# A change to a kernel

A Trainium2 kernel in raw Bass. Each change is traced through the code before it is run; then its result is given, and at the end why.

## The inputs

The reference program's inputs, by name, type and shape:

~~~text
x: float32 [4, 256, 256]
ctx_1024: float32 [4, 4096, 256]
mask_BxS2_bk0: bool [4, 4096]
L0_xattn_Wq_w: float32 [1024, 256]
L0_xattn_Wq_b: float32 [1024]
L0_xattn_out_w: float32 [256, 1024]
L0_xattn_out_b: float32 [256]
L0_attn_pos: float32 [511, 1, 256]
L0_attn_in_proj_weight: float32 [768, 256]
L0_attn_in_proj_bias: float32 [768]
L0_attn_pos_proj_weight: float32 [256, 256]
L0_attn_pos_proj_bias: float32 [256]
L0_attn_out_proj_weight: float32 [256, 256]
L0_attn_out_proj_bias: float32 [256]
L0_attn_r_w_bias: float32 [16, 16]
L0_attn_r_r_bias: float32 [16, 16]
L0_ffn_g_shared: float32 [256]
L0_ffn_W1_s: float32 [2, 256, 1024]
L0_ffn_b1_s: float32 [2, 1024]
L0_ffn_W2_s: float32 [2, 1024, 256]
L0_ffn_b2_s: float32 [2, 256]
L0_ffn_g_routed: float32 [256]
L0_ffn_W1_r: float32 [8, 256, 1024]
L0_ffn_b1_r: float32 [8, 1024]
L0_ffn_W2_r: float32 [8, 1024, 256]
L0_ffn_b2_r: float32 [8, 256]
L0_ffn_centroids: float32 [256, 8]
L1_xattn_Wq: float32 [256, 256]
L1_xattn_bq: float32 [256]
L1_xattn_Wkv: float32 [256, 512]
L1_xattn_bkv: float32 [512]
L1_xattn_Wo: float32 [256, 256]
L1_xattn_bo: float32 [256]
L1_attn_Wq: float32 [256, 256]
L1_attn_bq: float32 [256]
L1_attn_Wk: float32 [256, 256]
L1_attn_bk: float32 [256]
L1_attn_Wv: float32 [256, 256]
L1_attn_bv: float32 [256]
L1_attn_Wo: float32 [256, 256]
L1_attn_bo: float32 [256]
L1_attn_W1: float32 [256, 1024]
L1_attn_b1: float32 [1024]
L1_attn_W2: float32 [1024, 256]
L1_attn_b2: float32 [256]
L1_attn_g1: float32 [256]
L1_attn_beta1: float32 [256]
L1_attn_g2: float32 [256]
L1_attn_beta2: float32 [256]
L1_ffn_Wq: float32 [256, 256]
L1_ffn_bq: float32 [256]
L1_ffn_Wk: float32 [256, 256]
L1_ffn_bk: float32 [256]
L1_ffn_Wv: float32 [256, 256]
L1_ffn_bv: float32 [256]
L1_ffn_Wo: float32 [256, 256]
L1_ffn_bo: float32 [256]
L1_ffn_g1: float32 [256]
L1_ffn_be1: float32 [256]
L1_ffn_g2: float32 [256]
L1_ffn_be2: float32 [256]
L1_ffn_Wg: float32 [256, 8]
L1_ffn_bg: float32 [8]
L1_ffn_We: float32 [8, 256, 256]
L1_ffn_bexp: float32 [8, 256]
~~~

## The kernel

This version passes the check below. Parts that the changes do not touch are left out, as marked.

~~~python
from contextlib import ExitStack
import numpy as np
import concourse.bass as bass
from concourse import mybir
F32 = mybir.dt.float32
F16 = mybir.dt.float16
U8 = mybir.dt.uint8
U32 = mybir.dt.uint32
ALU = mybir.AluOpType
ACT = mybir.ActivationFunctionType
X_AXIS = mybir.AxisListType.X
P = 128
B, S, D, S2 = 4, 256, 256, 4096
T = B * S // P
KT = D // P
NTOK = B * S
H, HD = 16, 16
H0, DH0 = 16, 64
W0 = H0 * DH0
R0 = 2 * B - 1
HID = 1024
HM = HID // P
ER, ES = 8, 2
LN_EPS = 1e-5
RMS_EPS = float(np.finfo(np.float32).eps)
SCALE = float(HD) ** -0.5
GH = 4
NG = B * H // GH
CH = S2 // P
KB = 1024
NKB = S2 // KB
MASKED, UNMASK_ROW = -60000.0, 16384.0
R_MASK, R_MAX = 64, 65
SENTINEL = -5.0
HV = HD + 1
COLS = ["L0_xattn_Wq_b:8", "L0_attn_pos_proj_bias:2", "bq0:2", "L0_attn_r_r_bias:2", "L0_ffn_g_shared:2",
# ... lines 37 to 39 left out
ROWS = ["L0_xattn_out_b:256", "L0_attn_r_w_bias:256",
# ... lines 41 to 43 left out
def offsets(names):
    at, out = 0, {}
    for n in names:
        name, width = n.split(":")
        out[name] = (at, int(width))
        at += int(width)
    return out, at
COL_AT, NCOLS = offsets(COLS)
ROW_AT, NROWS = offsets(ROWS)
def build(nc, a, out, stop=99):
    with ExitStack() as top:
        def sem(name):
            return top.enter_context(nc.semaphore(name))
        def sb(name, shape, dt=F32, scope=top):
            return scope.enter_context(nc.sbuf_tensor(name, shape, dt))
        def dram(name, shape, dt):
            return nc.dram_tensor(name, shape, dt, kind="Internal").ap()
# ... lines 61 to 63 left out
        mask_scr = dram("mask_scr", [NG, S2], F16)
# ... lines 65 to 89 left out
        def col(name, i):
            at = COL_AT[name][0] + i
            return cols[:, at:at + 1]
        def row(name, lo=0, hi=None, parts=slice(0, P)):
            at, n = ROW_AT[name]
            return rows[parts, at + lo:at + (n if hi is None else hi)]
        psum = [top.enter_context(nc.psum_tensor(f"bank{i}", [P, 512], F32)) for i in range(4)]
        pair = [top.enter_context(nc.psum_tensor(f"pair{i}", [P, 1024], F32)) for i in range(2)]
# ... lines 98 to 114 left out
        s_x = sem("residual_updated")
# ... lines 116 to 123 left out
            def __init__(self, tiles=T):
                self.root, self.tiles = counted["norms"], counted["normed"]
                counted["norms"] += 1
                counted["normed"] += tiles
            def wait(self, eng, n):
                eng.wait_ge(s_nt, self.tiles + n)
        class Turn:
            def __init__(self, src, dests):
                self.src, self.dests = src, dests
                self.mm, self.ev = counted["turned"], counted["copied"]
                counted["turned"] += 4
                counted["copied"] += 4 * len(dests)
        class Steps:
            def __init__(self, eng, s):
                self.eng, self.s, self.n, self.base = eng, s, 0, 0
            def link(self, ins):
                ins.then_inc(self.s, 1)
                self.n += 1
            def settle(self):
                self.eng.wait_ge(self.s, self.base + self.n)
        def dve_rstd(dve, st, nm):
            dve.wait_ge(s_dev, nm.root + 1)
            st.link(dve.reciprocal(rstd[:, :], deviation[:, :]))
            st.settle()
            st.link(dve.tensor_tensor(rtmp[:, :], rstd[:, :], rstd[:, :], ALU.mult))
            st.settle()
            st.link(dve.tensor_tensor(rtmp[:, :], rtmp[:, :], var_eps[:, :], ALU.mult))
            st.settle()
            st.link(dve.tensor_scalar(rtmp[:, :], rtmp[:, :], -0.5, 1.5, ALU.mult, ALU.add))
            st.settle()
            st.link(dve.tensor_tensor(rstd[:, :], rstd[:, :], rtmp[:, :], ALU.mult))
            st.settle()
        def dve_norm(dve, st, nm, src, dst):
            for t in range(T):
                st.link(dve.bn_stats(stats[:, t, :], src[:, t, :]))
            st.settle()
            for t in range(T):
                st.link(dve.bn_aggr(meanvar[:, t, :], stats[:, t, :]))
            st.settle()
            dve.tensor_scalar(var_eps[:, :], meanvar[:, :, 1], LN_EPS, None, ALU.add).then_inc(s_var, 1)
            dve.wait_ge(s_var, nm.root + 1)
            dve_rstd(dve, st, nm)
            for t in range(T):
                dve.tensor_scalar(dst[:, t, :], src[:, t, :], meanvar[:, t, 0:1], rstd[:, t:t + 1],
                                  ALU.subtract, ALU.mult).then_inc(s_nt, 1)
            nm.wait(dve, T)
        def act_dev(act, nm):
            act.wait_ge(s_var, nm.root + 1)
            act.activation(deviation[:, :], var_eps[:, :], ACT.Sqrt).then_inc(s_dev, 1)
        def pe_turn(pe, tr, ready):
            for half in range(2):
                ready(half)
                for k in range(KT):
                    job = 2 * half + k
                    if job >= 2:
                        pe.wait_ge(s_tev, tr.ev + len(tr.dests) * (job - 1))
                    for j in range(4):
                        last = pe.transpose(bank[job % 2][:, j * P:(j + 1) * P],
                                            tr.src[:, 4 * half + j, k * P:(k + 1) * P], ident[:, :])
                    last.then_inc(s_tmm, 1)
# ... lines 184 to 197 left out
        def turned(eng, tr, half=1):
            eng.wait_ge(s_tev, tr.ev + len(tr.dests) * 2 * (half + 1))
        class Gemm:
            def __init__(self, name, lhs, w, residual=None):
                self.lhs, self.w, self.kt, self.banks = lhs, w, KT, (2, 3)
                self.mm = sem(f"{name}_product")
                self.ev = sem(f"{name}_taken") if residual is None else s_x
                self.base = 0 if residual is None else residual * T
        def pe_gemm(pe, g, tr):
            n = g.w.shape[2]
            for t in range(T):
                if t % 4 == 0:
                    turned(pe, tr, t // 4)
                if t >= len(g.banks):
                    pe.wait_ge(g.ev, g.base + t - len(g.banks) + 1)
                for k in range(g.kt):
                    last = pe.matmul(bank[g.banks[t % len(g.banks)]][:, 0:n], g.lhs[:, k, t * P:(t + 1) * P],
                                     g.w[:, k, :], start=(k == 0), stop=(k == g.kt - 1))
                last.then_inc(g.mm, 1)
        def gemm_out(g, t):
            return bank[g.banks[t % len(g.banks)]][:, 0:g.w.shape[2]]
        with ExitStack() as sc:
            CB = 8
            NCB = S2 // P // CB
            NBUF = 3
# ... lines 223 to 255 left out
        with ExitStack() as sc:
# ... lines 257 to 272 left out
            VC = CH // 4
# ... lines 274 to 334 left out
        NP_ = 4
# ... lines 336 to 352 left out
        turn3 = Turn(u, [(xT, None, None)])
        s_qx = sem("cross_q_product")
        s_qxh = sem("cross_q_high")
        s_qxl = sem("cross_q_low")
        s_qst = sem("cross_q_stored")
        s_init4 = sem("stack_rows_set")
        s_kq = [sem(f"group_loaded{i}") for i in range(2)]
        s_vl = [sem(f"group_values_loaded{i}") for i in range(2)]
        s_s1 = sem("scores_first_pass")
        s_mx = sem("partial_maxima")
        s_mxa = sem("group_maxima")
        s_mT = sem("maxima_transposed")
        s_mp = sem("maxima_parts")
        s_mrow = sem("maxima_rows_stored")
        s_s2 = sem("scores_second_pass")
        s_exp = sem("weights")
        s_pv = sem("weighted_values")
        s_oc = sem("weighted_values_copied")
# ... lines 371 to 377 left out
            def __init__(self, name, each):
                self.s, self.each = sem("self_" + name), each
        signals = {
            "fproj": Counted("qk_product", 8), "fhi": Counted("high_parts", 0),
            "flo": Counted("low_parts", 8),
            "fst": Counted("parts_stored", 64), "qk_loaded": Counted("stacks_loaded", 512),
            "rows_set": Counted("constant_rows_set", 3), "vproj": Counted("v_product", T),
            "vtaken": Counted("v_copied", T), "s1": Counted("scores_first_pass", B * H),
# ... lines 386 to 391 left out
        class SelfAttention:
            def __init__(self, turn, scope):
                i = f"self{turn}_"
                self.turn = turn
                self.hi = sb(i + "hi", [P, KT, NTOK], F16, scope)
                self.lo = sb(i + "lo", [P, KT, NTOK], F16, scope)
                self.k = sb(i + "k", [P, B * H, S], F16, scope)
                self.q = sb(i + "q", [P, B * H, S], F16, scope)
                self.v = sb(i + "v", [P, T, H, HV], F32, scope)
            def wait(self, eng, what, n):
                eng.wait_ge(signals[what].s, self.turn * signals[what].each + n)
# ... lines 403 to 446 left out
        s_wee = sem("expert6_accumulated")
        block = top.enter_context(nc.Block())
        N_START = 5
        ctx_blocks = [(b, c) for b in range(B) for c in range(NCB)]
        NPB = S2 // 512
        proj_blocks = [(b, c) for b in range(B) for c in range(NPB)]
        K_PER_STEP = 3
        FIRST_STEP = 8
        S1N = GH * 2 * (S2 // 512)
        GROUP_DMAS = 4 + 1 + 8
        def each_group(eng, body):
            body(0, 0, 1, True, False)
            body(1, 1, 1, False, False)
            with eng.Fori(0, (NG - 4) // 2) as i:
                for par in range(2):
                    body(2 * i + (2 + par), par, i + 2, False, False)
            body(NG - 2, 0, NG // 2, False, False)
            body(NG - 1, 1, NG // 2, False, True)
        def context_stored(eng):
            for i in range(3):
                eng.wait_ge(s_kst[i], 64 * len(range(i, 2 * len(proj_blocks), 3)))
            for i in range(2):
                eng.wait_ge(s_vst[i], 64 * 8)
            eng.wait_ge(s_mst, 16 * (H // GH))
        @block.sync
        def _(sp):
            def store():
                sp.wait_ge(s_x, min(stop, 6) * T)
                sp.dma_start(out.rearrange("b (h p) d -> p (b h) d", p=P), x[:, :, :]).then_inc(s_store, 16)
                sp.wait_ge(s_store, 16)
            sp.dma_start(x[:, :, :], a["x"].rearrange("b (h p) d -> p (b h) d", p=P)).then_inc(s_start, 16)
            sp.dma_start(ident[:, :], a["ident"]).then_inc(s_start, 16)
            sp.dma_start(cols[:, :], a["cols"]).then_inc(s_start, 16)
            sp.dma_start(rows[:, :], a["rows"].to_broadcast([P, NROWS])).then_inc(s_start, 16)
            sp.dma_start(row0[:, :], a["row0"].to_broadcast([P, W0])).then_inc(s_start, 16)
            sp.dma_start(w0q[:, :, :], a["w0qT"].rearrange("(k p) n -> p k n", p=P)).then_inc(s_wa, 16)
            sp.dma_start(w0o[:, :, :], a["w0oT"].rearrange("(k p) n -> p k n", p=P)).then_inc(s_wa, 16)
            sp.wait_ge(s_ones, NBUF)
            for n, (b, c) in enumerate(ctx_blocks):
                if n >= NBUF:
                    sp.wait_ge(s_gram_blk, n - NBUF + 1)
                src = a["ctx"][b].rearrange("(n p c) d -> n p c d", p=P, c=CB)[c]
                sp.dma_start(ctx_sb[n % NBUF][:, :, 0:D], src).then_inc(s_ctx[n % NBUF], 16)
                if n == 2:
                    for dst, name in ((b_in, "w1inT"), (b_q, "w1q"), (b_o, "w1oT"), (b_p, "w1pT"), (b_pos, "posT"),
# ... lines 492 to 530 left out
            sp.dma_start(r_w, a["r_w"].rearrange("w (k p) n -> p w k n", p=P)).then_inc(s_wb, 16)
            sp.wait_ge(s_x, 2 * T)
            context_stored(sp)
            sp.dma_start(cent[:, :, :], a["cent"].rearrange("(k p) n -> p k n", p=P)).then_inc(s_w3, 16)
            sp.dma_start(b2_all[:, :], a["b2_all"]).then_inc(s_w3, 16)
            def expert(n, e, par):
                one = bass.ds(e, 1)
                sp.dma_start(w_1[par][:, :, :], a["w1_all"][one].rearrange("o (k p) n -> (o p) k n", p=P))\
                    .then_inc(s_wexp[par], 16)
                sp.dma_start(w_2[par][:, :, :], a["w2_all"][one].rearrange("o (k p) n -> (o p) k n", p=P))\
                    .then_inc(s_wexp[par], 16)
                sp.dma_start(b_1[par][:, :], a["b1_all"][one].rearrange("o p n -> (o p) n")).then_inc(s_wexp[par], 16)
            expert(0, ER, 0)
            expert(1, ER + 1, 1)
# ... lines 545 to 551 left out
            for k in range(KT):
                sp.wait_ge(s_qxl, 2 * (k + 1))
                for part, src in enumerate((q_hi, q_lo)):
                    for g in range(2):
                        sp.dma_start(q_scr[:, 2 * k + g, part].rearrange("b f q -> f b q"),
                                     src[64 * g:64 * g + 64, k, :].rearrange("f (b q) -> f b q", b=B)).then_inc(s_qst, 16)
            sp.wait_ge(s_qst, 16 * 8)
            sp.wait_ge(s_init4, 6)
            k_g = k_scr.rearrange("b g s f n -> (b g) s f n")
            q_g = q_scr.rearrange("b g s f n -> (b g) s f n")
            def load_group(g, par):
                one = bass.ds(g, 1)
                b_row = mask_scr[one, :].rearrange("o (x n) -> o x n", x=1).to_broadcast([1, GH, S2])
                for r, part in enumerate((0, 0, 1, 1)):
                    sp.dma_start(kst[par][16 * r:16 * r + 16, :, :],
                                 k_g[one, part].rearrange("o (h d) n -> (o d) h n", d=HD)).then_inc(s_kq[par], 16)
                sp.dma_start(kst[par][R_MASK:R_MASK + 1, :, :], b_row).then_inc(s_kq[par], 16)
                for dst in (qa[par], qb[par]):
                    for r, part in enumerate((0, 1, 0, 1)):
                        sp.dma_start(dst[16 * r:16 * r + 16, :, :],
                                     q_g[one, part].rearrange("o (h d) n -> (o d) h n", d=HD)).then_inc(s_kq[par], 16)
                sp.dma_start(vst[par][:, :, :], v_scr[one].rearrange("o p c n -> (o p) c n")).then_inc(s_vl[par], 16)
            def max_rows(par):
                for i in range(3):
                    sp.dma_start(qb[par][R_MAX + i:R_MAX + i + 1, :, :], m_prt[0:2 * GH, i, :]).then_inc(s_mrow, 16)
            load_group(0, 0)
            sp.wait_ge(s_mp, 1)
            max_rows(0)
            def next_group(g, par, turn, first, last):
                if last:
                    return
                if not first:
                    sp.wait_ge(s_pv, g * CH)
                load_group(g + 1, 1 - par)
                sp.wait_ge(s_mp, g + 2)
                max_rows(1 - par)
            each_group(sp, next_group)
            def self_io(sa, scr, tensors):
                for n, what in enumerate(tensors):
                    sa.wait(sp, "flo", 4 * (n + 1))
                    for part, src in enumerate((sa.hi, sa.lo)):
                        sp.dma_start(scr[n, part].rearrange("(k p) q -> p k q", p=P), src[:, :, :]).then_inc(signals["fst"].s, 16)
                    sa.wait(sp, "fst", 32 * (n + 1))
                    if n == 0:
                        sa.wait(sp, "rows_set", 3)
                    order, dst = ((0, 1, 0, 1), sa.q) if what == "q" else ((0, 0, 1, 1), sa.k)
                    for r, part in enumerate(order):
                        for b in range(B):
                            sp.dma_start(dst[16 * r:16 * r + 16, b * H:(b + 1) * H, :],
                                         scr[n, part].rearrange("(h d) (b q) -> b d h q", d=HD, b=B)[b])\
                                .then_inc(signals["qk_loaded"].s, 16)
                sa.wait(sp, "mp", 1)
                for i in range(3):
                    sp.dma_start(sa.q[R_MAX + i:R_MAX + i + 1, :, :], sa_parts[:, i, :]).then_inc(signals["mrow"].s, 16)
            sa_parts = m_prt
            if stop <= 4:
# ... lines 608 to 628 left out
        def _(pe):
            def tiles_ready(nm):
                return lambda half: nm.wait(pe, 4 * (half + 1))
# ... lines 632 to 645 left out
            def gram_of(b):
                if b >= 1:
                    pe.wait_ge(s_grame, 2 * b)
                for c in range(NCB):
                    n = b * NCB + c
                    pe.wait_ge(s_ctx[n % NBUF], 16 * (n // NBUF + 1))
                    for j in range(CB):
                        for m in range(KT):
                            last = pe.matmul(bank[m][:, 0:D + 1], ctx_sb[n % NBUF][:, j, m * P:(m + 1) * P],
                                             ctx_sb[n % NBUF][:, j, :], start=(c == 0 and j == 0),
                                             stop=(c == NCB - 1 and j == CB - 1))
                    last.then_inc(s_gram_blk, 1)
# ... lines 658 to 686 left out
            def logits_of(b):
                pe.wait_ge(s_kv0e, 4 * (b + 1))
                for hf in range(2):
                    t = 2 * b + hf
                    if b >= 1:
                        pe.wait_ge(s_lgs, t - 1)
                    for m in range(W0 // P):
                        last = pe.matmul(pair[hf][:, m * P:(m + 1) * P], q0T[:, m, t * P:(t + 1) * P], kv0[:, m, :],
                                         start=(m % 4 == 0), stop=(m % 4 == 3), skip_group_check=True)
                    last.then_inc(s_lg, 1)
# ... lines 697 to 832 left out
                        pe.wait_ge(s_qxl, job - 1)
                    for k in range(KT):
                        last = pe.matmul(bank[2 + job % 2], wqo_x[:, 0, k, m * P:(m + 1) * P],
                                         xT[:, k, half * 512:(half + 1) * 512], start=(k == 0), stop=(k == KT - 1))
                    last.then_inc(s_qx, 1)
            pe.wait_ge(s_qxl, 4)
            def first_pass(g, par, i):
                h, qt, kb = i // 16, (i // 8) % 2, i % 8
                if not (par is None and i < 2):
                    pe.wait_ge(s_mx, g * S1N + (i - 1))
                par = par or 0
                pe.matmul(bank[i % 2], qa[par][:, h, qt * P:(qt + 1) * P],
                          kst[par][:, h, kb * 512:(kb + 1) * 512], start=True, stop=True).then_inc(s_s1, 1)
            def turn_maxima(g, first):
                pe.wait_ge(s_mxa, g + 1)
                if not first:
                    pe.wait_ge(s_on, g - 1)
                pe.transpose(bank[3][0:2 * GH, 0:P], mx[:, 0:2 * GH], ident[:, :]).then_inc(s_mT, 1)
            def group_ready(g, par, n):
                pe.wait_ge(s_kq[par], n * (16 * GROUP_DMAS))
            def weigh(g, par, c, turn, first):
                pe.wait_ge(s_exp, g * CH + (c + 1))
                if c == 0:
                    pe.wait_ge(s_vl[par], turn * 16)
                    if not first:
                        pe.wait_ge(s_oc, g * GH)
                slot = (par * CH + c) % NP_
                for h in range(GH):
                    last = pe.matmul(bank[2][32 * h:32 * h + HV, 0:S], vst[par][:, c, h * HV:(h + 1) * HV],
                                     pexp[slot][:, h, :], start=(c == 0), stop=(c == CH - 1))
                last.then_inc(s_pv, 1)
            def turn_out(g, par, first):
                pe.wait_ge(s_oc, g * GH + GH)
                if not first:
                    pe.wait_ge(s_on, g)
                for qt in range(2):
                    last = pe.transpose(bank[3][:, 256 + qt * P:256 + (qt + 1) * P], oT[par][:, qt * P:(qt + 1) * P],
                                        ident[:, :])
                last.then_inc(s_oT, 1)
            def weigh_group(g, par, turn, first, last_group):
                pe.wait_ge(s_mrow, g * 48 + 48)
                done = 0
                for c in range(CH):
                    if not (first and c < 2):
                        pe.wait_ge(s_exp, g * CH + (c - 1))
                    for h in range(GH):
                        last = pe.matmul(pair[c % 2][:, h * S:(h + 1) * S], kst[par][:, h, c * P:(c + 1) * P],
                                         qb[par][:, h, :], start=True, stop=True)
                    last.then_inc(s_s2, 1)
                    if c >= 1:
                        weigh(g, par, c - 1, turn, first)
                    if c == 2 and not first:
                        turn_out(g - 1, 1 - par, isinstance(g, int) and g == 1)
                    if not last_group and c >= FIRST_STEP:
                        if c == FIRST_STEP:
                            group_ready(g + 1, 1 - par, turn + par)
                        for i in range(done, min(done + K_PER_STEP, S1N)):
                            first_pass(g + 1, 1 - par, i)
                        done = min(done + K_PER_STEP, S1N)
                        if c == CH - 2:
                            turn_maxima(g + 1, first)
                assert last_group or done == S1N
                weigh(g, par, CH - 1, turn, first)
            group_ready(0, 0, 1)
            for i in range(S1N):
                first_pass(0, None, i)
            turn_maxima(0, True)
            each_group(pe, weigh_group)
            turn_out(NG - 1, 1, False)
            pe_turn(pe, turn3o, lambda half: pe.wait_ge(s_tok3, B))
            pe_gemm(pe, gemm3, turn3o)
            if stop <= 4:
                return
            def self_proj(sa, ws, nprod):
                for n in range(2):
                    for m in range(KT):
                        for half in range(2):
# ... lines 910 to 912 left out
                            for w in range(nprod):
                                for k in range(KT):
                                    last = pe.matmul(bank[4 + w], ws[n * nprod + w][:, k, m * P:(m + 1) * P],
                                                     xT[:, k, half * 512:(half + 1) * 512], start=(k == 0),
                                                     stop=(k == KT - 1))
                            last.then_inc(signals["fproj"].s, 1)
            def self_values(sa, w):
                for t in range(T):
                    if t >= 2:
                        sa.wait(pe, "vtaken", t - 1)
                    for k in range(KT):
                        last = pe.matmul(bank[2 + t % 2][:, 0:D], xT[:, k, t * P:(t + 1) * P], w[:, k, :],
                                         start=(k == 0), stop=(k == KT - 1))
                    last.then_inc(signals["vproj"].s, 1)
            def self_attention(sa):
                sa.wait(pe, "qk_loaded", 16 * 32)
                sa.wait(pe, "rows_set", 3)
                for n in range(B * H):
                    hp, qt = divmod(n, 2)
# ... lines 932 to 941 left out
                def weigh(n):
                    g, c = divmod(n, 2)
                    sa.wait(pe, "exp", n + 1)
                    if c == 0 and g >= 1:
                        sa.wait(pe, "oc", GH * g)
                    if n == 0:
                        sa.wait(pe, "vtaken", T)
                    b, g4 = divmod(g, H // GH)
                    for h in range(GH):
                        last = pe.matmul(bank[2][32 * h:32 * h + HV, 0:S], sa.v[:, 2 * b + c, g4 * GH + h, :],
                                         pexp[n % NP_][:, h, :], start=(c == 0), stop=(c == 1))
                    last.then_inc(signals["pv"].s, 1)
                def turn_out(g):
                    sa.wait(pe, "oc", GH * (g + 1))
                    if g >= 1:
                        sa.wait(pe, "on", g)
                    for qt in range(2):
                        last = pe.transpose(bank[3][:, 256 + qt * P:256 + (qt + 1) * P],
                                            oT[g % 2][:, qt * P:(qt + 1) * P], ident[:, :])
                    last.then_inc(signals["oT"].s, 1)
# ... lines 962 to 1115 left out
            def expert(n, par, first):
                for job in range(2 * HM):
                    half, m = divmod(job, HM)
                    act.wait_ge(s_w1, n * 2 * HM + job + 1)
                    if m == 0 and not first:
                        act.wait_ge(s_w2, (n - 1) * T + 4 * (half + 1))
                    act.activation(hid[:, m, half * 512:(half + 1) * 512], bank[job % 4], ACT.Gelu,
                                   bias=b_1[par][:, m:m + 1]).then_inc(s_gelu, 1)
# ... lines 1124 to 1142 left out
            def exp_group(g, par, turn, first, last):
                for c in range(CH):
                    act.wait_ge(s_s2, g * CH + (c + 1))
                    if not (first and c < NP_):
                        act.wait_ge(s_pv, g * CH + (c - NP_ + 1))
                    slot = (par * CH + c) % NP_
                    act.activation(pexp[slot][:, :, :].rearrange("p h q -> p (h q)"), pair[c % 2][:, :], ACT.Exp,
                                   scale=SCALE).then_inc(s_exp, 1)
# ... lines 1151 to 1154 left out
            def self_exp(sa):
                for n in range(2 * NG):
                    sa.wait(act, "s2", n + 1)
                    if n >= NP_:
                        sa.wait(act, "pv", n - NP_ + 1)
                    act.activation(pexp[n % NP_][:, :, :].rearrange("p h q -> p (h q)"), pair[n % 2][:, :], ACT.Exp,
                                   scale=SCALE).then_inc(signals["exp"].s, 1)
# ... lines 1162 to 1195 left out
        def _(dve):
# ... lines 1197 to 1202 left out
            def bcast(ap, n):
                return ap.to_broadcast(list(ap.shape[:-1]) + [n])
            def per_tile_rows(name, n=T):
                at = ROW_AT[name][0]
                return rows[:, at:at + D].rearrange("p (o d) -> p o d", o=1).to_broadcast([P, n, D])
# ... lines 1208 to 1336 left out
            def add_out(g, dst, src):
                for t in range(T):
                    dve.wait_ge(g.mm, t + 1)
                    dve.tensor_tensor(dst[:, t, :], src[:, t, :], gemm_out(g, t), ALU.add).then_inc(g.ev, 1)
# ... lines 1341 to 1370 left out
            def top_two():
                for t in range(T):
                    st.link(dve.max(top8[:, t, :], score[:, t, 0:ER]))
                st.settle()
                st.link(dve.memset(top8[:, :, 2:8], SENTINEL))
                st.settle()
                for t in range(T):
                    st.link(dve.match_replace(rest[:, t, :], top8[:, t, :], score[:, t, :], 0.0))
                st.settle()
# ... lines 1380 to 1411 left out
            dve.wait_ge(s_acc, (ER + ES) * T)
            for t in range(T):
                dve.tensor_tensor(x[:, t, :], x[:, t, :], tok[:, t, :], ALU.add).then_inc(s_x, 1)
            if stop <= 3:
                return
            dve.wait_ge(s_x, 3 * T)
            dve.memset(kst[0][64:128, :, :], 1.0).then_inc(s_init4, 1)
            dve.memset(kst[1][64:128, :, :], 1.0).then_inc(s_init4, 1)
            for q_ in (*qa, *qb):
                st.link(dve.memset(q_[64:128, :, :], 0.0))
            st.link(dve.memset(oT[0][:, :], 0.0))
            st.link(dve.memset(oT[1][:, :], 0.0))
            st.settle()
            for q_ in (*qa, *qb):
                dve.memset(q_[R_MASK:R_MASK + 1, :, :], UNMASK_ROW).then_inc(s_init4, 1)
            dve_norm(dve, st, norm3, x, u)
            for m in range(KT):
                for half in range(2):
                    job = 2 * m + half
                    dve.wait_ge(s_qxh, job + 1)
                    dve.scalar_tensor_tensor(out=q_lo[:, m, half * 512:(half + 1) * 512], in0=bank[2 + job % 2],
                                             scalar=col("L1_xattn_bq", m), in1=q_hi[:, m, half * 512:(half + 1) * 512],
                                             op0=ALU.add, op1=ALU.subtract).then_inc(s_qxl, 1)
            def group_max(g, i):
                dve.wait_ge(s_s1, g * S1N + (i + 1))
                dve.tensor_reduce(mx_part[:, i:i + 1], bank[i % 2], X_AXIS, ALU.max).then_inc(s_mx, 1)
            def split_max(st, src, rws, s_out):
                st.link(dve.tensor_scalar(m_neg[rws, :], src, -1.0, None, ALU.mult))
                st.settle()
                st.link(dve.tensor_copy(m_prt[rws, 0, :], m_neg[rws, :]))
                st.settle()
                st.link(dve.tensor_tensor(m_res[rws, :], m_neg[rws, :], m_prt[rws, 0, :], ALU.subtract))
                st.settle()
                st.link(dve.tensor_copy(m_prt[rws, 1, :], m_res[rws, :]))
                st.settle()
                dve.tensor_tensor(m_prt[rws, 2, :], m_res[rws, :], m_prt[rws, 1, :], ALU.subtract).then_inc(s_out, 1)
            def group_maxima(g):
                dve.wait_ge(s_mx, g * S1N + S1N)
                dve.tensor_reduce(mx[:, 0:2 * GH], mx_part[:, :].rearrange("p (j k) -> p j k", k=8), X_AXIS, ALU.max)\
                    .then_inc(s_mxa, 1)
            def group_parts(st, g, first):
                dve.wait_ge(s_mT, g + 1)
                if not first:
                    dve.wait_ge(s_mrow, g * 48)
                split_max(st, bank[3][0:2 * GH, 0:P], slice(0, 2 * GH), s_mp)
            def copy_out(s_out, par):
                for h in range(GH):
                    dve.tensor_copy(oT[par][32 * h:32 * h + HV, :], bank[2][32 * h:32 * h + HV, 0:S]).then_inc(s_out, 1)
            def normalise(st, g, s_out):
                o = bank[3][:, 256:512].rearrange("p (q h d) -> p q h d", q=2, h=GH)
                st.link(dve.reciprocal(den[:, :, :], o[:, :, :, HD]))
                st.settle()
                dst = o_grp[:, g] if isinstance(g, int) else o_grp[:, bass.ds(g, 1)].rearrange("p o q h d -> p (o q) h d")
                dve.tensor_tensor(dst, o[:, :, :, 0:HD], bcast(den[:, :, :].rearrange("p q (h o) -> p q h o", o=1), HD),
                                  ALU.mult).then_inc(s_out, 1)
            def gather(s_out, bias):
                for b in range(B):
                    src = o_grp[:, 4 * b:4 * b + 4].rearrange("p g q h d -> p q g (h d)")
                    bias_b = row(bias).rearrange("p (o g c) -> p o g c", o=1, c=GH * HD).to_broadcast([P, 2, 4, GH * HD])
                    dst = tok[:, 2 * b:2 * b + 2, :].rearrange("p q (g c) -> p q g c", c=GH * HD)
                    dve.tensor_tensor(dst, src, bias_b, ALU.add).then_inc(s_out, 1)
            for i in range(S1N):
                group_max(0, i)
            group_maxima(0)
            group_parts(st, 0, True)
            grp = Steps(dve, s_grp)
            STEPS = 5
            def group_vector(g, par, turn, first, last):
                grp.base, grp.n = g * STEPS, 0
                for c in range(CH):
                    if c == 2 and first:
                        grp.link(dve.memset(den[:, :, :], 1.0))
                    elif c == 2:
                        dve.wait_ge(s_oT, g)
                        normalise(grp, g - 1, s_on)
                    if not last and c >= FIRST_STEP:
                        lo = (c - FIRST_STEP) * K_PER_STEP
                        for i in range(lo, min(lo + K_PER_STEP, S1N)):
                            group_max(g + 1, i)
                        if lo < S1N <= lo + K_PER_STEP:
                            group_maxima(g + 1)
                if not last:
                    group_parts(grp, g + 1, False)
                    assert grp.n == STEPS
                dve.wait_ge(s_pv, g * CH + CH)
                copy_out(s_oc, par)
            each_group(dve, group_vector)
            dve.wait_ge(s_oT, NG)
            normalise(st, NG - 1, s_on)
            dve.wait_ge(s_on, NG)
            gather(s_tok3, "bv_x")
            dve.wait_ge(s_tok3, B)
            st.link(dve.tensor_tensor(x[:, :, :], x[:, :, :], per_tile_rows("L1_xattn_bo"), ALU.add))
            st.settle()
            add_out(gemm3, x, x)
            if stop <= 4:
                return
            dve.wait_ge(s_x, 4 * T)
            def self_setup(sa):
                dve.memset(sa.k[64:128, :, :], 1.0).then_inc(signals["rows_set"].s, 1)
                dve.memset(sa.q[64:128, :, :], 0.0).then_inc(signals["rows_set"].s, 1)
                dve.memset(sa.v[:, :, :, HD:HV], 1.0).then_inc(signals["rows_set"].s, 1)
            def self_take_values(sa):
                for t in range(T):
                    sa.wait(dve, "vproj", t + 1)
                    dve.tensor_copy(sa.v[:, t, :, 0:HD], bank[2 + t % 2][:, 0:D].rearrange("p (h d) -> p h d", d=HD))\
                        .then_inc(signals["vtaken"].s, 1)
            def self_attention(sa):
                for n in range(B * H):
# ... lines 1521 to 1523 left out
                    dve.tensor_reduce(dst, bank[4 + n % 4].rearrange("p (i k) -> p i k", i=2), X_AXIS, ALU.max)\
                        .then_inc(signals["mx"].s, 1)
                sa.wait(dve, "mT", 1)
                split_max(st, bank[3][:, 0:P], slice(0, P), signals["mp"].s)
                for g in range(NG):
                    sa.wait(dve, "pv", 2 * (g + 1))
                    copy_out(signals["oc"].s, g % 2)
                    if g >= 1:
                        sa.wait(dve, "oT", g)
                        normalise(st, g - 1, signals["on"].s)
                sa.wait(dve, "oT", NG)
                normalise(st, NG - 1, signals["on"].s)
                sa.wait(dve, "on", NG)
            self_setup(sa5)
            dve_norm(dve, st, norm4a, x, u)
            dve_norm(dve, st, norm4b, u, tok)
            dve.wait_ge(s_rope, 32)
            for job in range(8):
                n, m, half = job // 4, (job // 2) % 2, job % 2
                i = job % 2
                sa5.wait(dve, "fproj", job + 1)
                if job >= 1:
                    sa5.wait(dve, "flo", job)
                if job == 4:
                    sa5.wait(dve, "fst", 32)
                tb = lambda ap: ap[:, :].rearrange("p (o q) -> p o q", o=1).to_broadcast([P, 2, S])
                v2 = lambda ap: ap.rearrange("p (b q) -> p b q", b=2)
# ... lines 1551 to 1559 left out
                st.settle()
                dve.tensor_tensor(sa5.lo[:, m, hc], rot_a[i][:, :], sa5.hi[:, m, hc], ALU.subtract).then_inc(signals["flo"].s, 1)
            self_take_values(sa5)
            self_attention(sa5)
# ... lines 1564 to 1574 left out
            for t in range(T):
                dve.wait_ge(s_m2, t + 1)
                dve.tensor_tensor(x[:, t, :], x[:, t, :], bank[2 + t % 2][:, 0:D], ALU.add).then_inc(s_x, 1)
            if stop <= 5:
                return
            dve.wait_ge(s_x, 5 * T)
            self_setup(sa6)
            dve_norm(dve, st, norm6, x, u)
            for job in range(8):
                n, m, half = job // 4, (job // 2) % 2, job % 2
                hc = slice(half * 512, (half + 1) * 512)
                sa6.wait(dve, "fhi", job + 1)
                dve.scalar_tensor_tensor(out=sa6.lo[:, m, hc], in0=bank[4], scalar=col(("L1_ffn_bq", "L1_ffn_bk")[n], m),
                                         in1=sa6.hi[:, m, hc], op0=ALU.add, op1=ALU.subtract).then_inc(signals["flo"].s, 1)
            self_take_values(sa6)
            self_attention(sa6)
# ... lines 1591 to 1630 left out
            for e in range(ER // 2):
                for t in range(T):
                    dve.wait_ge(s_we, n + 1)
                    for j in range(2):
                        if e or j:
                            dve.wait_ge(s_wee, 2 * n + 1 if j else 2 * (n - T) + 2)
                        dve.scalar_tensor_tensor(out=tok[:, t, :], in0=bank[4 + n % 4][:, j * D:(j + 1) * D],
                                                 scalar=gate_t[:, t, 2 * e + j:2 * e + j + 1], in1=tok[:, t, :],
# ... lines 1639 to 1644 left out
            for t in range(T):
                dve.tensor_tensor(x[:, t, :], x[:, t, :], tok[:, t, :], ALU.add).then_inc(s_x, 1)
            dve.wait_ge(s_x, 6 * T)
        @block.gpsimd
        def _(pool):
            if stop <= 1:
                return
            pool.wait_ge(s_x, T)
            for i in range(2):
                pool.memset(v_st[i][:, :, :, :], 1.0).then_inc(s_vones, 1)
            pool.wait_ge(s_m8, 16)
            pool.tensor_scalar(m_16[:, :], m_u32[:, :].bitcast(U8), MASKED, None, ALU.mult).then_inc(s_m16, 1)
            pool.wait_ge(s_m16, 1)
            for j in range(H // GH):
                pool.dma_start(mask_scr.rearrange("(b j) n -> j b n", b=B)[j], m_16[:, :]).then_inc(s_mst, 16)
            for n, (b, c) in enumerate(proj_blocks):
                for m in range(KT):
                    job = 2 * n + m
                    i = job % 3
                    pool.wait_ge(s_kf, 2 * (job + 1))
                    if job >= 3:
                        pool.wait_ge(s_kst[i], 64 * (job // 3))
                    pool.tensor_tensor(k_lo[i][:, :], k_f[job % 2][:, :], k_hi[i][:, :], ALU.subtract).then_inc(s_klo, 1)
def kernel(**inputs):
    import concourse.bacc as bacc
    from concourse.bass_utils import run_bass_kernel_spmd as run
    i = {n: np.asarray(v) for n, v in inputs.items()}
    def t(name):
        return i[name].T
    pos_in_head = np.arange(P) % HD
# ... lines 1675 to 1721 left out
    for name, v in arrays.items():
        v = np.ascontiguousarray(v)
        held[f"in_{name}"] = v
        aps[name] = nc.dram_tensor(f"in_{name}", v.shape, mybir.dt.from_np(v.dtype), kind="ExternalInput").ap()
    out = nc.dram_tensor("out", (B, S, D), F32, kind="ExternalOutput").ap()
# ... lines 1727 to 1730 left out
~~~

## The check

Each version is built for the chip and then run in the instruction-level simulator with its race detector on. The run must end, and the outputs must be finite and agree with the reference within bounds. A version can fail by a data race, a semaphore race, a deadlock, NaN or inf, wrong values, a read of memory that it has not written, or a refusal by the build. The simulator fills memory that was never written with NaN and refuses most reads of bytes that still belong to an earlier tile.

## Change 1, to the kernel above

~~~diff
--- before.py
+++ after.py
@@ -356,7 +356,10 @@
         s_qxl = sem("cross_q_low")
         s_qst = sem("cross_q_stored")
         s_init4 = sem("stack_rows_set")
-        s_kq = [sem(f"group_loaded{i}") for i in range(2)]
+        s_qz = sem("query_rows_zeroed")
+        s_qa = [sem(f"group_queries_loaded{i}") for i in range(2)]
+        s_qb = [sem(f"group_queries_again_loaded{i}") for i in range(2)]
+        s_kh = [[sem(f"group_keys{h}_loaded{i}") for h in range(GH)] for i in range(2)]
         s_vl = [sem(f"group_values_loaded{i}") for i in range(2)]
         s_s1 = sem("scores_first_pass")
         s_mx = sem("partial_maxima")
@@ -450,10 +453,13 @@
         ctx_blocks = [(b, c) for b in range(B) for c in range(NCB)]
         NPB = S2 // 512
         proj_blocks = [(b, c) for b in range(B) for c in range(NPB)]
-        K_PER_STEP = 3
-        FIRST_STEP = 8
         S1N = GH * 2 * (S2 // 512)
-        GROUP_DMAS = 4 + 1 + 8
+        FIRST_STEP, MAX_STEP = 6, 26
+        def first_pass_at(c):
+            n = MAX_STEP - FIRST_STEP
+            def upto(k):
+                return min(max(k - FIRST_STEP, 0), n) * S1N // n
+            return range(upto(c), upto(c + 1))
         def each_group(eng, body):
             body(0, 0, 1, True, False)
             body(1, 1, 1, False, False)
@@ -561,15 +567,17 @@
             q_g = q_scr.rearrange("b g s f n -> (b g) s f n")
             def load_group(g, par):
                 one = bass.ds(g, 1)
-                b_row = mask_scr[one, :].rearrange("o (x n) -> o x n", x=1).to_broadcast([1, GH, S2])
-                for r, part in enumerate((0, 0, 1, 1)):
-                    sp.dma_start(kst[par][16 * r:16 * r + 16, :, :],
-                                 k_g[one, part].rearrange("o (h d) n -> (o d) h n", d=HD)).then_inc(s_kq[par], 16)
-                sp.dma_start(kst[par][R_MASK:R_MASK + 1, :, :], b_row).then_inc(s_kq[par], 16)
-                for dst in (qa[par], qb[par]):
+                def q_parts(dst, s_):
                     for r, part in enumerate((0, 1, 0, 1)):
                         sp.dma_start(dst[16 * r:16 * r + 16, :, :],
-                                     q_g[one, part].rearrange("o (h d) n -> (o d) h n", d=HD)).then_inc(s_kq[par], 16)
+                                     q_g[one, part].rearrange("o (h d) n -> (o d) h n", d=HD)).then_inc(s_, 16)
+                q_parts(qa[par], s_qa[par])
+                for h in range(GH):
+                    for part in range(2):
+                        src = k_g[one, part, h * HD:(h + 1) * HD, :].to_broadcast([2, HD, S2])
+                        sp.dma_start(kst[par][32 * part:32 * part + 32, h, :], src).then_inc(s_kh[par][h], 16)
+                    sp.dma_start(kst[par][R_MASK:R_MASK + 1, h, :], mask_scr[one, :]).then_inc(s_kh[par][h], 16)
+                q_parts(qb[par], s_qb[par])
                 sp.dma_start(vst[par][:, :, :], v_scr[one].rearrange("o p c n -> (o p) c n")).then_inc(s_vl[par], 16)
             def max_rows(par):
                 for i in range(3):
@@ -836,8 +844,12 @@
                                          xT[:, k, half * 512:(half + 1) * 512], start=(k == 0), stop=(k == KT - 1))
                     last.then_inc(s_qx, 1)
             pe.wait_ge(s_qxl, 4)
-            def first_pass(g, par, i):
+            def first_pass(g, par, turn, i):
                 h, qt, kb = i // 16, (i // 8) % 2, i % 8
+                if i == 0:
+                    pe.wait_ge(s_qa[par or 0], turn * 64)
+                if i % 16 == 0:
+                    pe.wait_ge(s_kh[par or 0][h], turn * 48)
                 if not (par is None and i < 2):
                     pe.wait_ge(s_mx, g * S1N + (i - 1))
                 par = par or 0
@@ -848,8 +860,6 @@
                 if not first:
                     pe.wait_ge(s_on, g - 1)
                 pe.transpose(bank[3][0:2 * GH, 0:P], mx[:, 0:2 * GH], ident[:, :]).then_inc(s_mT, 1)
-            def group_ready(g, par, n):
-                pe.wait_ge(s_kq[par], n * (16 * GROUP_DMAS))
             def weigh(g, par, c, turn, first):
                 pe.wait_ge(s_exp, g * CH + (c + 1))
                 if c == 0:
@@ -871,31 +881,33 @@
                 last.then_inc(s_oT, 1)
             def weigh_group(g, par, turn, first, last_group):
                 pe.wait_ge(s_mrow, g * 48 + 48)
-                done = 0
+                pe.wait_ge(s_qb[par], turn * 64)
                 for c in range(CH):
+                    beside = [] if last_group else list(first_pass_at(c))
                     if not (first and c < 2):
                         pe.wait_ge(s_exp, g * CH + (c - 1))
                     for h in range(GH):
                         last = pe.matmul(pair[c % 2][:, h * S:(h + 1) * S], kst[par][:, h, c * P:(c + 1) * P],
                                          qb[par][:, h, :], start=True, stop=True)
-                    last.then_inc(s_s2, 1)
-                    if c >= 1:
-                        weigh(g, par, c - 1, turn, first)
-                    if c == 2 and not first:
+                        if h == GH - 1:
+                            last.then_inc(s_s2, 1)
+                        if h % 2 and beside:
+                            first_pass(g + 1, 1 - par, turn + par, beside.pop(0))
+                    if c >= 2:
+                        weigh(g, par, c - 2, turn, first)
+                    elif not first:
+                        weigh(g - 1, 1 - par, CH - 2 + c, None, False)
+                    if c == 4 and not first:
                         turn_out(g - 1, 1 - par, isinstance(g, int) and g == 1)
-                    if not last_group and c >= FIRST_STEP:
-                        if c == FIRST_STEP:
-                            group_ready(g + 1, 1 - par, turn + par)
-                        for i in range(done, min(done + K_PER_STEP, S1N)):
-                            first_pass(g + 1, 1 - par, i)
-                        done = min(done + K_PER_STEP, S1N)
-                        if c == CH - 2:
-                            turn_maxima(g + 1, first)
-                assert last_group or done == S1N
-                weigh(g, par, CH - 1, turn, first)
-            group_ready(0, 0, 1)
+                    for i in beside:
+                        first_pass(g + 1, 1 - par, turn + par, i)
+                    if not last_group and c == MAX_STEP:
+                        turn_maxima(g + 1, first)
+                if last_group:
+                    weigh(g, par, CH - 2, turn, first)
+                    weigh(g, par, CH - 1, turn, first)
             for i in range(S1N):
-                first_pass(0, None, i)
+                first_pass(0, None, 1, i)
             turn_maxima(0, True)
             each_group(pe, weigh_group)
             turn_out(NG - 1, 1, False)
@@ -1415,15 +1427,8 @@
             if stop <= 3:
                 return
             dve.wait_ge(s_x, 3 * T)
-            dve.memset(kst[0][64:128, :, :], 1.0).then_inc(s_init4, 1)
-            dve.memset(kst[1][64:128, :, :], 1.0).then_inc(s_init4, 1)
-            for q_ in (*qa, *qb):
-                st.link(dve.memset(q_[64:128, :, :], 0.0))
             st.link(dve.memset(oT[0][:, :], 0.0))
             st.link(dve.memset(oT[1][:, :], 0.0))
-            st.settle()
-            for q_ in (*qa, *qb):
-                dve.memset(q_[R_MASK:R_MASK + 1, :, :], UNMASK_ROW).then_inc(s_init4, 1)
             dve_norm(dve, st, norm3, x, u)
             for m in range(KT):
                 for half in range(2):
@@ -1479,23 +1484,25 @@
             def group_vector(g, par, turn, first, last):
                 grp.base, grp.n = g * STEPS, 0
                 for c in range(CH):
-                    if c == 2 and first:
+                    if c == 2 and not first:
+                        dve.wait_ge(s_pv, g * CH)
+                        copy_out(s_oc, 1 - par)
+                    if c == 5 and first:
                         grp.link(dve.memset(den[:, :, :], 1.0))
-                    elif c == 2:
+                    elif c == 5:
                         dve.wait_ge(s_oT, g)
                         normalise(grp, g - 1, s_on)
-                    if not last and c >= FIRST_STEP:
-                        lo = (c - FIRST_STEP) * K_PER_STEP
-                        for i in range(lo, min(lo + K_PER_STEP, S1N)):
+                    if not last:
+                        for i in first_pass_at(c):
                             group_max(g + 1, i)
-                        if lo < S1N <= lo + K_PER_STEP:
-                            group_maxima(g + 1)
+                            if i == S1N - 1:
+                                group_maxima(g + 1)
                 if not last:
                     group_parts(grp, g + 1, False)
                     assert grp.n == STEPS
-                dve.wait_ge(s_pv, g * CH + CH)
-                copy_out(s_oc, par)
             each_group(dve, group_vector)
+            dve.wait_ge(s_pv, NG * CH)
+            copy_out(s_oc, 1)
             dve.wait_ge(s_oT, NG)
             normalise(st, NG - 1, s_on)
             dve.wait_ge(s_on, NG)
@@ -1507,10 +1514,6 @@
             if stop <= 4:
                 return
             dve.wait_ge(s_x, 4 * T)
-            def self_setup(sa):
-                dve.memset(sa.k[64:128, :, :], 1.0).then_inc(signals["rows_set"].s, 1)
-                dve.memset(sa.q[64:128, :, :], 0.0).then_inc(signals["rows_set"].s, 1)
-                dve.memset(sa.v[:, :, :, HD:HV], 1.0).then_inc(signals["rows_set"].s, 1)
             def self_take_values(sa):
                 for t in range(T):
                     sa.wait(dve, "vproj", t + 1)
@@ -1534,7 +1537,6 @@
                 sa.wait(dve, "oT", NG)
                 normalise(st, NG - 1, signals["on"].s)
                 sa.wait(dve, "on", NG)
-            self_setup(sa5)
             dve_norm(dve, st, norm4a, x, u)
             dve_norm(dve, st, norm4b, u, tok)
             dve.wait_ge(s_rope, 32)
@@ -1578,7 +1580,6 @@
             if stop <= 5:
                 return
             dve.wait_ge(s_x, 5 * T)
-            self_setup(sa6)
             dve_norm(dve, st, norm6, x, u)
             for job in range(8):
                 n, m, half = job // 4, (job // 2) % 2, job % 2
@@ -1665,6 +1666,27 @@
                     if job >= 3:
                         pool.wait_ge(s_kst[i], 64 * (job // 3))
                     pool.tensor_tensor(k_lo[i][:, :], k_f[job % 2][:, :], k_hi[i][:, :], ALU.subtract).then_inc(s_klo, 1)
+            if stop <= 3:
+                return
+            pool.wait_ge(s_x, 3 * T)
+            for n, q_ in enumerate((*qa, *qb)):
+                pool.memset(q_[64:128, :, :], 0.0).then_inc(s_qz, 1)
+                pool.wait_ge(s_qz, n + 1)
+                pool.memset(q_[R_MASK:R_MASK + 1, :, :], UNMASK_ROW).then_inc(s_init4, 1)
+            for n, k_ in enumerate(kst):
+                pool.wait_ge(s_init4, 4 + n)
+                pool.memset(k_[64:128, :, :], 1.0).then_inc(s_init4, 1)
+            if stop <= 4:
+                return
+            for n, sa in ((4, sa5), (5, sa6)):
+                pool.wait_ge(s_x, n * T)
+                pool.memset(sa.v[:, :, :, HD:HV], 1.0).then_inc(signals["rows_set"].s, 1)
+                sa.wait(pool, "rows_set", 1)
+                pool.memset(sa.k[64:128, :, :], 1.0).then_inc(signals["rows_set"].s, 1)
+                sa.wait(pool, "rows_set", 2)
+                pool.memset(sa.q[64:128, :, :], 0.0).then_inc(signals["rows_set"].s, 1)
+                if stop <= 5:
+                    return
 def kernel(**inputs):
     import concourse.bacc as bacc
     from concourse.bass_utils import run_bass_kernel_spmd as run
~~~

### Trace

1. The hunks in order.
 - Semaphores: `s_kq` is replaced by `s_qa`, `s_qb`, `s_kh[par][h]`; `s_qz` is new.
 - Schedule: `first_pass_at(c)` spreads 64 first passes over steps 6 to 25; maxima turn at step 26.
 - `load_group`: `qa`, then per head two key DMAs and one mask DMA, then `qb`, then `vst`.
 - PE: new waits in `first_pass`; `group_ready` gone; `weigh` lags two steps and crosses groups; `turn_out` at c=4; banks 0 to 3 and both pairs.
 - DVE: memsets of `kst`, `qa`, `qb` and one `st.settle()` removed; `copy_out` moves to c=2 of the next group, `normalise` to c=5; `self_setup` removed.
 - Pool: takes over those memsets, with `s_init4`, `s_qz`, `rows_set`.

2. Semaphore totals. `q_parts` makes 4 DMAs, 64 per turn; each head has 2+1 DMAs, 48 per turn. `each_group` gives turn = g//2+1. The next group gets `turn + par`: g=0 gives 1 for group 1; g=1 gives 2 for group 2; g=2 (turn 2, par 0) gives 2 for group 3; g=14 (turn 8) gives 8 for group 15. These match. All waits ask for the full sum. Can increments of the following turn come before the wait? They are issued only after `sp.wait_ge(s_pv, g * CH)`, beyond the PE's waits. No.

3. The new key DMA. `k_g[one, part, h*HD:(h+1)*HD, :]` is [1,16,4096], broadcast to [2,16,4096]; the destination is 32 partitions by 4096. Rows 0-15 and 16-31 get part 0, rows 32-63 get part 1 twice, as the old order (0,0,1,1) did; f = 16h+d also agrees. Is a differing shape accepted? `max_rows` already copies [8,128] into [1,4,256], so equal counts with different shapes are accepted there. The SBUF side steps partitions in dim 0 only. A source may repeat, per the DMA page. Only two engines may carry it, which is speed. The mask DMA is [1,4096] to [1,4096].

4. Overwrites by `load_group(g+1)` into parity 1-par. The last readers of group g-1 are the scores (`kst`, `qb`), first pass (`qa`) and `weigh(g-1, .., 31)` (`vst`). The last now runs at c=1 of group g, and it raises `s_pv` to g*32, the value SP waits for. For g=1 this is 32, before the first pass of group 2 at c=6. No cycle: weighing g-1 itself waits only for exp of g-1, and the `s_mrow` and `s_qb` waits ahead of it on PE are met by DMAs that SP issues before this wait. Initial group 1 load has untouched buffers.

5. Reads of loaded data. First pass i=0 waits `s_qa`; i=0,16,32,48 wait `s_kh` for h=0..3. All heads of group g are therefore waited before its scores. `s_qb[par] >= turn*64` stands at the head of `weigh_group`, beside `s_mrow`. `vst` is waited at `weigh` c=0 with a real turn; the calls with turn `None` have c=30,31 and never use it. Closed.

6. Weigh count. Group 0: iterations 2..31 weigh 0..29. Group 1: iterations 0,1 weigh 30,31 of group 0. Group 15 adds 30 and 31 after the loop. `s_pv` totals 512. Slot is c%4 as CH=32. Exp of (g,0) needs `s_pv` g*32-3, while g*32-2 is reached by the end of g-1. Exp (g,2) needs g*32-1, made at PE iteration 0. Exp (g,16) needs g*32+13, made by weigh 12 at iteration 14, before score 16. Neither side starves.

7. PSUM bank 2. `weigh(g,..,0)` starts new sums at iteration 2 after `s_oc >= g*GH`. DVE's c=2 waits `s_pv >= g*CH` and then copies four heads. PE reaches that count at iteration 1, and DVE reaches c=2 after `group_parts(g)`, whose transpose was issued at step 26 of g-1. Closed both ways. `oT[1-par]` was last read by a transpose already waited through `s_oT`.

8. Bank 3. `turn_out(g-1)` at c=4 needs `s_oc` g*4, given above. Could it collide with the maxima read of group g? PE passed `s_mrow >= g*48+48`, whose DMAs follow `s_mp`, so the read is over. `normalise` at c=5 raises `s_on` to g; `turn_maxima(g+1)` at 26 waits for g when not first. For g=0 nothing was normalised and the maxima read is behind `s_mrow`. The last `turn_out(15)` waits `s_oc` 64 and `s_on` 15; the final DVE copy uses `oT[1]`, parity of 15.

9. First passes. n=20: c=6 gives range(0,3), c=10 gives range(12,16), c=25 gives range(60,64); 64 in all. PE and DVE call the same function. At most two are popped between heads, the rest follow. i waits `s_mx >= g*64+i-1`; DVE's earlier reduces need only `s_s1`. Does DVE stand blocked before them? At c=5 it waits `s_oT >= g`, issued by PE at c=4. Closed. The inserted matmuls go to banks 0/1 and each is its own group. `mx` is rewritten only after DVE waited the previous `s_mT`.

10. `Steps` count. One link (den memset or reciprocal) plus four in `split_max` makes 5, equal to `STEPS`. The removed `st.settle()` after the `oT` memsets: `dve_norm` settles the cumulative count soon after.

11. Pool, stage 4. It waits `s_x >= 3*T`, the same release as DVE's old position. Zero memset, `s_qz` n+1, then row 64, so overlapping writes are ordered. `s_init4` gets 4 and then 2, total 6, and SP's `wait_ge(s_init4, 6)` precedes every load. PE reads rows 64-127 only after the loads. The buffers are SBUF, which the Trainium skill's GPSIMD page allows for memset. Operands start at partition 64, and same rows belong to the same cores.

12. Pool, self attention. Each turn makes three `rows_set` increments, matching `Counted(.., 3)`; SP waits 3 before loading `q` and `k`, PE waits 3 before attending. Turn 1 increments come only after `s_x` 5T, past all turn 0 waits. Is `sa.v` contested? Pool writes `HD:HV` and DVE `0:HD` with no order between them. The bytes are disjoint fp32 words, stride 17, so they are not the same memory. This would matter only under a bounding-range comparison. DVE no longer orders `k`, `q` rows, and does not touch them.

13. Space and limits. No buffer grows. Semaphores rise by 11 (13 new, 2 removed); the total cannot be formed from the printed lines. Partly left-out `self_attention` and `self_proj` are not judged.

14. Forecast: no fault was found. The riskiest access is the delayed `weigh` and `copy_out` handoff of bank 2 across groups, closed by `pe.wait_ge(s_oc, g * GH)` and `dve.wait_ge(s_pv, g * CH)`. Remaining doubts are the interleaved `sa.v` columns and the reshaping key DMA. A pass is expected.

Verdict before the run: it passes the check (chance of passing: 83 in 100).

### Result

The version passed the check.

## Why change 1 passed

A near version failed with a data race:

~~~text
RaceCondition: Serialization hazard (Pool instruction with Q7 core 4 writing SBUF partitions 64-79 then Pool instruction with Q7 core 0 writing SBUF partitions 64-79): the earlier instruction is Pool instruction #87 and engine Pool is only synchronized with Pool instructions through #86 when the current instruction issues; two Q7 cores both reading, or both writing, the same 16 SBUF partitions at the same time can corrupt data and hang the Pool engine (seen on trn2 hardware). Make the Pool engine wait for the earlier instruction's completion before it issues the current one.
Earlier instruction:
[cut]
~~~

From that version to this one (the hunks that bear on the fault; 4 others are left out):

~~~diff
--- before.py
+++ after.py
@@ -1670,5 +1674,6 @@
                 pool.wait_ge(s_qz, n + 1)
                 pool.memset(q_[R_MASK:R_MASK + 1, :, :], UNMASK_ROW).then_inc(s_init4, 1)
-            for k_ in kst:
+            for n, k_ in enumerate(kst):
+                pool.wait_ge(s_init4, 4 + n)
                 pool.memset(k_[64:128, :, :], 1.0).then_inc(s_init4, 1)
             if stop <= 4:
@@ -1677,5 +1682,7 @@
                 pool.wait_ge(s_x, n * T)
                 pool.memset(sa.v[:, :, :, HD:HV], 1.0).then_inc(signals["rows_set"].s, 1)
+                sa.wait(pool, "rows_set", 1)
                 pool.memset(sa.k[64:128, :, :], 1.0).then_inc(signals["rows_set"].s, 1)
+                sa.wait(pool, "rows_set", 2)
                 pool.memset(sa.q[64:128, :, :], 0.0).then_inc(signals["rows_set"].s, 1)
                 if stop <= 5:
~~~

The easiest place to break is the Pool code that takes over the row memsets. By the settled rule, Q7 cores count from an operand's start partition. `pool.memset(sa.v[:, :, :, HD:HV], 1.0)` starts at 0, so core 4 writes partitions 64-79. The next memset, `sa.k[64:128, :, :]`, starts at 64, so core 0 writes the same partitions. The tensors differ, so no byte overlap shows this.

`sa.wait(pool, "rows_set", 1)` holds the second until the first has completed. The near version lacked it. Its message (core 4 writing 64-79, then core 0, synchronised only through the instruction before #87) fits this pair. It is likely the `sa5` pair, since the message names no operand. The other candidate, the last `k_lo` op followed by the first `q_[64:128]` memset, is separated by `pool.wait_ge(s_x, 3 * T)`, reached only after `context_stored(sp)` and the `cent` load.

The `kst` waits and `rows_set` 2 separate memsets that all start at 64, with equal core maps, so this hazard does not need them. The return to `sa6.v` at start 0 is behind `s_x` 5T, and its own wait asks for 3 + 1 = 4.

In the kernel before the change, DVE did these memsets, so no Q7 core was involved. The rule comes from the message.

On a chip. No chip run of this version is shown, and a pass in the simulator leaves that open.

The trace in hindsight. Steps 4 to 9 decided the schedule part: weighing lags two steps, `s_pv` reaches g*32 at iteration 1, bank 2 is handed over through `s_oc`, and 64 first passes fall on steps 6 to 25. Step 11 checked core maps only among operands starting at 64. Step 12 counted three `rows_set` increments but never compared `sa.v` at start 0 with `sa.k` at start 64, nor cited the wait between them, so the sharpest risk stayed unexamined. The pass settles, for the checker, the `sa.v` column doubt and the reshaping key DMA. Step 13 left the semaphore total and the left-out parts of `self_attention` and `self_proj` unjudged.

To carry over. When memsets move to Pool, compare the start partitions of Pool operands that no wait separates, even on different tensors: a start-0 write that also covers partitions 64-79, followed by a start-64 write, puts two Q7 cores on the same 16 partitions unless a Pool wait or an explicit drain completes the first.
